# A change to a kernel

A Trainium2 kernel in raw Bass. Each change is traced through the code before it is run; then its result is given, and at the end why.

## The inputs

From the reference program:

~~~python
kernel_name = 'mk_xattn_ffn_d1_seqx_r4_236a9b'
_drawn_inputs = setup_inputs
def setup_inputs(seed: int=0):
    np.random.seed(seed)
    _w = jnp.asarray
    def _rec_inputs():
        import jax
        import jax.numpy as jnp
        _rk = jax.random.key(seed)
        x = -0.0002928 + 1 * jax.random.normal(jax.random.fold_in(_rk, 1), (2, 1024, 256), jnp.float32)
        _lenS = 1024 - jax.random.randint(jax.random.fold_in(_rk, 7), (2,), 0, max(1, 1024 // 4) + 1, jnp.int32)
        _lenS2 = 154 - jax.random.randint(jax.random.fold_in(_rk, 8), (2,), 0, max(1, 154 // 4) + 1, jnp.int32)
        _ctx_1024P = jax.random.normal(jax.random.fold_in(_rk, 11), (2, 16, 256), jnp.float32)
        _ctx_1024c = jax.random.dirichlet(jax.random.fold_in(_rk, 511), 0.3 * jnp.ones((16,), jnp.float32), (2, 154))
        _ctx_1024t = jnp.einsum('bsk,bkd->bsd', _ctx_1024c, _ctx_1024P)
        _ctx_1024t = _ctx_1024t * jax.lax.rsqrt(jnp.mean(jnp.square(_ctx_1024t)) + 1e-12) * 0.953939
        ctx_1024 = 0.000227908 + 0.99994 * (_ctx_1024t + 0.3 * jax.random.normal(jax.random.fold_in(_rk, 611), (2, 154, 256), jnp.float32))
        return (x, ctx_1024)
    x, ctx_1024 = _rec_inputs()
    def _L0_xattn_setup():
        import jax, jax.numpy as jnp
        import numpy as np
        HEADS = 16
        key = jax.random.key(seed)
        ks = jax.random.split(key, 6)
        b, n, m, dim = (2, 512, 128, 256)
        s = dim ** (-0.5)
        return {'x': jax.random.normal(ks[0], (b, n, dim), jnp.float32), 'mem': jax.random.normal(ks[1], (b, m, dim), jnp.float32), 'Wq': jax.random.normal(ks[2], (dim, dim), jnp.float32) * s, 'Wkv': jax.random.normal(ks[3], (dim, 2 * dim), jnp.float32) * s, 'Wout': jax.random.normal(ks[4], (dim, dim), jnp.float32) * s, 'bout': jnp.zeros((dim,), jnp.float32)}
    _L0_xattn_all = _L0_xattn_setup()
    _L0_xattn_in = {k: v for k, v in _L0_xattn_all.items() if k in ('Wq', 'Wkv', 'Wout', 'bout')}
    del _L0_xattn_all
    def _L0_ffn_setup():
        import jax, jax.numpy as jnp
        import numpy as np
        key = jax.random.key(seed)
        k0, k1, k2, k3 = jax.random.split(key, 4)
        B, S, D, F, E = (8, 512, 256, 512, 8)
        x = jax.random.normal(k0, (B, S, D), dtype=jnp.float32)
        Wg = jax.random.normal(k1, (D, E), dtype=jnp.float32) * 0.02
        W1 = jax.random.normal(k2, (E, D, F), dtype=jnp.float32) * 0.02
        W2 = jax.random.normal(k3, (E, F, D), dtype=jnp.float32) * 0.02
        return {'x': x, 'Wg': Wg, 'W1': W1, 'W2': W2}
    _L0_ffn_all = _L0_ffn_setup()
    _L0_ffn_in = {k: v for k, v in _L0_ffn_all.items() if k in ('Wg', 'W1', 'W2')}
    del _L0_ffn_all
    return {'x': x, 'ctx_1024': ctx_1024, 'L0_xattn_Wq': _L0_xattn_in['Wq'], 'L0_xattn_Wkv': _L0_xattn_in['Wkv'], 'L0_xattn_Wout': _L0_xattn_in['Wout'], 'L0_xattn_bout': _L0_xattn_in['bout'], 'L0_ffn_Wg': _L0_ffn_in['Wg'], 'L0_ffn_W1': _L0_ffn_in['W1'], 'L0_ffn_W2': _L0_ffn_in['W2']}
def setup_inputs(seed=0):
    import zlib
    import numpy as np
    out = dict(_drawn_inputs(seed))
    spreads = {'L0_xattn_bout': (0.0, 0.1)}
    factors = {'L0_ffn_Wg': 4.095, 'L0_ffn_W1': 3.907, 'L0_ffn_W2': 3.83}
    for name, (base, spread) in spreads.items():
        noise = np.random.default_rng([zlib.crc32(name.encode()), seed]).standard_normal(out[name].shape)
        drawn = base * np.exp(spread * noise) if base else spread * noise
        out[name] = jnp.asarray(drawn.astype(out[name].dtype))
    for name, factor in factors.items():
        out[name] = (out[name] * factor).astype(out[name].dtype)
    return out
~~~

## The kernel

This version passes the check below. Parts that the changes do not touch are left out, as marked.

~~~python
from contextlib import ExitStack
import concourse.bass as bass
from concourse import mybir
F32 = mybir.dt.float32
BF16 = mybir.dt.bfloat16
I32 = mybir.dt.int32
U32 = mybir.dt.uint32
U16 = mybir.dt.uint16
ALU = mybir.AluOpType
ACT = mybir.ActivationFunctionType
AX = mybir.AxisListType
P = 128
NB = 2
S = 1024
M = 154
D = 256
# ... lines 17 to 25 left out
T = NB * S
TT = T // P
E = 8
F = 512
FT = F // P
CAP = T // E
NS = (T + E * (P - 1)) // P + 1
# ... lines 33 to 42 left out
XW = 2 * D
RING = 4
XRING = 6
NST = 3
NS = -(-NS // RING) * RING
NS_MOST = (T // P + E // 2) // RING * RING
# ... lines 49 to 96 left out
def xattn_ffn(nc, x, ctx, Wq, Wkv, Wout, bout, Wg, W1, W2, out, rows_d, qd, kd, sums_d, recs_d, force_shift=False):
    es = ExitStack()
    with es:
        def sb(name, shape, dt=F32):
            return es.enter_context(nc.sbuf_tensor(name, shape, dt))
        def sem(name):
            return es.enter_context(nc.semaphore(name))
# ... lines 104 to 106 left out
        wts = sb("wts", [P, E * KT * F + E * FT * D])
# ... lines 108 to 110 left out
        v_all = wts[:, E * KT * F + E * FT * D - VN:].rearrange("p (b t n) -> p b t n", b=NB, t=JT)
        E_EARLY = (E * FT * D - VN) // (FT * D)
# ... lines 113 to 149 left out
        flat_t = sb("pbuf", [P, TT * XW])
# ... lines 151 to 170 left out
        before = sb("before", [P, P], BF16)
# ... lines 172 to 192 left out
        ps = es.enter_context(nc.psum_tensor("ps", [P, 4096], F32))
        def bank(i):
            return ps[:, 512 * i:512 * i + 512]
# ... lines 196 to 206 left out
        xs_in = [sem(f"xs_in{i}") for i in range(XRING)]
        sent = [sem(f"sent{i}") for i in range(RING)]
# ... lines 209 to 257 left out
        scaled = sem("scaled")
        pv_upper = sem("pv_upper")
        last_raw = sem("last_raw")
        flip_ready = sem("flip_ready")
        on_done = sem("on_done")
        back_ready = sem("back_ready")
        back_done = sem("back_done")
        wo_ready = sem("wo_ready")
        x1_done = sem("x1_done")
        xn2s_done = sem("xn2s_done")
        refined = sem("refined")
        ve2_done = sem("ve2_done")
        sqrt2_done = sem("sqrt2_done")
        mean_made = sem("mean_made")
        wgc_done = sem("wgc_done")
        woT_done = sem("woT_done")
        extra_done = sem("extra_done")
        lxT_done = sem("lxT_done")
        lx_done = sem("lx_done")
        lsub_done = sem("lsub_done")
        lexp_done = sem("lexp_done")
        probs_done = sem("probs_done")
        pt_ready = sem("pt_ready")
        cand_made = sem("cand_made")
        cmp_made = sem("cmp_made")
        cnt_done = sem("cnt_done")
        acnt_done = sem("acnt_done")
        tot_ready = sem("tot_ready")
        sel_done = sem("sel_done")
        selT_ready = sem("selT_ready")
        ind_done = sem("ind_done")
        tot_there = sem("tot_there")
        tot_done = sem("tot_done")
        n_ready = sem("n_ready")
        route_made = sem("route_made")
        size_done = sem("size_done")
        rank_ready = sem("rank_ready")
        of_tile_done = sem("of_tile_done")
        tile_v_done = sem("tile_v_done")
        row_v_done = sem("row_v_done")
        selT_read = sem("selT_read")
        gint_made = sem("gint_made")
        gate_cut = sem("gate_cut")
        gate_there = sem("gate_there")
        gate_v_done = sem("gate_v_done")
        gates_ready = sem("gates_ready")
        texp_done = sem("texp_done")
        tile_made = sem("tile_made")
        slots_ready = sem("slots_ready")
        idx_done = sem("idx_done")
        index_there = sem("index_there")
        fx_ready = sem("fx_ready")
        fx_done = sem("fx_done")
        fh_ready = sem("fh_ready")
# ... lines 312 to 317 stand in the diff
            q = [[("q", b, m, n0, 512) for n0 in range(0, S, 512)] for m in range(KT)]
            k = [[("k", b, m, a, z - a) for (a, z) in ((0, M), (M, M + 512), (M + 512, J))] for m in range(KT)]
            v = [("v", b, t) for t in range(0, JT, 2)]
            flip = [[("t", b, q4, c) for c in range(KT)] for q4 in range(2)]
            return q, k, v, flip
        q0, k0, v0, flip0 = jobs_of(0)
        q1, k1, v1, flip1 = jobs_of(1)
        JOBS = ([("c", 0), ("c", 1), k0[0][0], k0[1][0]] + flip0[0] + [k1[0][0], k1[1][0],
                q0[0][0], v0[0], k0[0][1], ("s", 0), ("w", 0)] + flip0[1]
                + [v0[1], q0[0][1], k0[0][2], q0[1][0], k0[1][1], v0[2], q0[1][1], ("g", 0), k0[1][2], v0[3]] + flip1[0]
                + [v0[4], ("l", 0), q1[0][0]] + flip1[1]
                + [k1[0][1], ("m", 0), q1[1][0], ("n", 0), q1[0][1], k1[1][1], k1[0][2], v1[0], ("o", 0), q1[1][1], ("l", 1),
                   k1[1][2], v1[1], ("m", 1), v1[2], v1[3], v1[4], ("n", 1), ("o", 1)])
        NBK = 8
        def job_bank(jn):
            return bank((jn - len(JOBS)) % NBK)
        def flipped(b, end):
            q4s = min(end - M - 1, S - 1) // 512 + 1 if end > M else 0
            return 1 + max(i for i, jn in enumerate(TR) if JOBS[jn][1] == b and (JOBS[jn][0] == "c" or JOBS[jn][2] < q4s))
        QK = [n for n, j in enumerate(JOBS) if j[0] in "qk"]
        TR = [n for n, j in enumerate(JOBS) if j[0] in "tc"]
        def pieces_until(b, m):
            return 1 + max(i for i, jn in enumerate(QK) if JOBS[jn][1] == b and JOBS[jn][2] <= m)
        VJ = [n for n, j in enumerate(JOBS) if j[0] == "v"]
        PER_HALF = 5
        PER_B = PER_HALF * KT
        def n2_col(i):
            kind, b, m, n0, w = JOBS[QK[i]]
            return b * PER_B + m * PER_HALF + (n0 // 512 if kind == "q" else S // 512 + (n0 + 512 - M) // 512)
        assert sorted(n2_col(i) for i in range(len(QK))) == list(range(len(QK)))
        def stores(slot, n):
            return len([i for i in range(n) if i % NPIECES == slot])
        work_at = [0]
        def work(n):
            a = mid[:, work_at[0]:work_at[0] + n]
            work_at[0] += n
            assert work_at[0] <= NB * NG * S
            return a
        of_tile = work(TT * NS // 2).bitcast(BF16).rearrange("p (t n) -> p t n", t=TT)
        token_v = work(2 * TT * NS // 2).bitcast(BF16).rearrange("p (t c n) -> p t c n", t=TT, c=2)
        gate_v = work(TT * 3 * NS // 2).bitcast(BF16).rearrange("p (t c n) -> p t c n", t=TT, c=3)
        in_tile = [work(RUN * P // 2).bitcast(BF16).rearrange("p (c i) -> p c i", i=RUN) for _ in range(TT // RUN)]
        xT_sb = [work(D) for _ in range(2)]
        hT_sb = [work(F) for _ in range(2)]
        y_sb = [work(D) for _ in range(RING)]
        xs_sb = [work(XW) for _ in range(XRING)]
        WTILES = list(range(QT)) + [12, 13, 14, 15, 8, 9, 10, 11]
        WBANK = [0, 1, 2, 3, 1, 7, 2, 3] + [1, 7, 2, 3] * 2
        BACK = [0, 6]
        HC = GH * HD
        on_sb = piece_f[:, 0:2 * 5 * HC].rearrange("p (a c) -> p a c", a=2)
        w2c_sb = [flat[:, FT * D * (4 + i):FT * D * (5 + i)] for i in range(2)]
        w1c_sb = [piece_f[:, i * KT * F:(i + 1) * KT * F] for i in range(2)]
# ... lines 371 to 400 left out
        r_exp = rwork(1, NS)
# ... lines 402 to 409 left out
        r_mark = rwork(1, NS)
        r_tilev = rwork(1, TT * NS // 2).bitcast(BF16).rearrange("p (t n) -> p t n", t=TT)
        gate_ps = bank(6)[:, 0:3 * TT].rearrange("p (c t) -> p c t", c=3)
        fcol_n = flat[:, QT * D:QT * D + RUN * P // 2].bitcast(BF16).rearrange("p (c i) -> p c i", i=RUN)
        none_v = flat[:, QT * D + RUN * P // 2:QT * D + RUN * P // 2 + NS].bitcast(BF16)
        r_tx = rwork(2, NS * E)
        lower_e = rwork(2, P // 2).bitcast(BF16)
        ident_2 = rwork(2, P // 2).bitcast(BF16)
        slot_tok = sb("slot_tok", [P, NS], U32)
        slot_gate = sb("slot_gate", [P, NS])
        more = sb("more", [P, 1], I32)
        r_texp = sb("r_texp", [P, NS], I32)
# ... lines 422 to 425 left out
        r_cmp = [flat[:, FT * D * 6 + i * P:FT * D * 6 + (i + 1) * P] for i in range(2 * UPPER)]
# ... lines 427 to 446 left out
        def _(sp):
# ... lines 448 to 489 left out
            def second_weights(es):
                weights(es, FT * D, w2_sb, W2, w2_in, FT)
# ... lines 492 to 558 left out
            for u in range(RING):
                sp.wait_ge(sent[u], 16 * (NS_MOST // RING))
            with sp.If(fl > 0):
                for u in range(RING):
                    sp.wait_ge(sent[u], 16 * (NS // RING))
        @blk.gpsimd
        def _(pool):
# ... lines 566 to 616 left out
            def scale(g):
                b, k, at = g // NG, g % NG // 2, GH * HD * (g % 2)
                pool.wait_ge(v_in, min(g + 4, 2 * NG))
                pool.wait_ge(packed, 16 * GH * (g + 1))
                pool.wait_ge(den_in, 16 * GH * (g + 1))
                if g + 2 < 2 * NG:
                    pool.wait_ge(mask_done, (g + 2) * ((NSTEP - 1) * GH) + (NARROW - 1) * GH)
                for n0 in range(0, S, S // SCALE_CUTS):
                    mine = pk[at:at + GH * HD, b, k, n0:n0 + S // SCALE_CUTS]
                    last = nc.gpsimd.tensor_tensor(mine, mine, den[at:at + GH * HD, n0:n0 + S // SCALE_CUTS], ALU.mult)
                last.then_inc(scaled, 1)
                pool.wait_ge(scaled, g + 1)
            for g in range(2 * NG - 1):
                if g + 2 < 2 * NG:
                    pool.wait_ge(pv_done, (g + 1) * NSTEP + 2)
                    load_v(g % 2, (g + 2) // NG, (g + 2) % NG // 2)
                if g > 0:
                    scale(g - 1)
            scale(2 * NG - 2)
            pool.wait_ge(pv_done, 2 * NG * NSTEP + 2)
            nc.gpsimd.memset(r_one, 1.0).then_inc(route_made, 1)
            nc.gpsimd.memset(r_keep, 1.0).then_inc(route_made, 1)
            nc.gpsimd.memset(r_ind[:, 0:TT], 0.0).then_inc(route_made, 1)
            nc.gpsimd.tensor_tensor(lower_e, before[:, :], prev_e[:, :], ALU.subtract).then_inc(route_made, 1)
            nc.gpsimd.memset(none_v[:, 0:NS], float(T // P)).then_inc(route_made, 1)
            nc.gpsimd.memset(none_v[:, NS:], 0.0).then_inc(route_made, 1)
            nc.gpsimd.tensor_scalar(ident_2, ident_b[:, :], 2.0, None, ALU.mult).then_inc(route_made, 1)
            nc.gpsimd.tensor_scalar(fcol_n, fcol[:, :, None].broadcast_to([P, P, RUN]), -1.0, None, ALU.mult).then_inc(route_made, 1)
            nc.gpsimd.tensor_scalar(r_mark, fcol[:, 0:NS], float(P), TO_TILES, ALU.mult, ALU.add).then_inc(route_made, 1)
            nc.gpsimd.tensor_scalar(r_tilev, fcol[:, 0:TT, None].broadcast_to([P, TT, NS]), float(P), float(T),
                                    ALU.mult, ALU.subtract).then_inc(route_made, 1)
            pool.wait_ge(route_made, 10)
            nc.gpsimd.memset(r_keep.rearrange("p (t e) -> p t e", e=E)[:, :, 0:1], 0.0).then_inc(route_made, 1)
            nc.gpsimd.tensor_scalar(lower_e, lower_e, 1.0 / TT, None, ALU.mult).then_inc(route_made, 1)
            for half in range(2):
                pool.wait_ge(cand_made, 1 + UPPER * half)
                for n, w in enumerate(WEIGHTS[half]):
                    if n + 1 < UPPER:
                        for j in range(1, 3):
                            nc.gpsimd.tensor_scalar(r_cmp[2 * n + j - 1], r_key[half], 1.0 / w, (3 - j) / 4.0, ALU.mult,
                                                    ALU.add).then_inc(cmp_made, 1)
            pool.wait_ge(gint_made, 1)
            gate = r_gint.bitcast(F32)
            nc.gpsimd.tensor_copy(r_gs[:, 0, :], gate).then_inc(gate_cut, 1)
            pool.wait_ge(gate_cut, 1)
            nc.gpsimd.tensor_tensor(r_gate, gate, r_gs[:, 0, :], ALU.subtract).then_inc(gate_cut, 1)
            pool.wait_ge(gate_cut, 2)
            nc.gpsimd.tensor_copy(r_gs[:, 1, :], r_gate).then_inc(gate_cut, 1)
            pool.wait_ge(gate_cut, 3)
            nc.gpsimd.tensor_tensor(r_gs[:, 2, :], r_gate, r_gs[:, 1, :], ALU.subtract).then_inc(gate_cut, 1)
            pool.wait_ge(idx_done, 1)
            pool.wait_ge(rows_sent, 16 * 2 * (TT // 4))
            def take(k):
                pool.sem_inc(index_there, 1)
                pool.indirect_dma_start(xs_sb[k % XRING], None, rows_d[:, :], bass.IndirectOffsetOnAxis(slot_tok[:, k:k + 1], 0),
# ... lines 672 to 686 stand in the diff
            fl = pool.value_load(more[0:1, 0:1], min_val=0, max_val=1)
            with pool.If(fl > 0):
                for k in range(NS_MOST, NS):
                    take(k)
                for k in range(NS_MOST, NS):
                    give(k)
        @blk.scalar
        def _(act):
            def root(c):
                act.wait_ge(ve_done, c + 1)
                nc.scalar.activation(rstd[:, 4 * c:4 * c + 4], ve[:, 4 * c:4 * c + 4], ACT.Sqrt).then_inc(sqrt_done, 1)
            act.wait_ge(ones_made, 1)
            nc.scalar.activation(warm[:, 0:1], ones_b[0:1, 0:1], ACT.Sqrt)
            act.dma_start(ctx_sb[:, :, 0, :], ctx[:, 0:P, :].rearrange("b p d -> p b d")).then_inc(ctx_in, 16)
            act.dma_start(ctx_sb[0:M - P, :, 1, :], ctx[:, P:M, :].rearrange("b p d -> p b d")).then_inc(ctx_in, 16)
            root(0)
            nqk = nt = 0
            part_due = None
            def square(i):
                w = JOBS[QK[i]][4]
                act.wait_ge(hi_done, i + 1)
                if i >= NSQ:
                    act.wait_ge(norm_done, i - NSQ + 1)
                nc.scalar.activation(sq[:, i % NSQ, 0:w], piece[:, i % NPIECES, 0, 0:w], ACT.Square).then_inc(sq_done, 1)
            for jn, job in enumerate(JOBS):
                if job[0] in "nosgm":
                    continue
                act.wait_ge(proj_ready, jn + 1)
                bk, b = job_bank(jn), job[1]
                if job[0] == "t":
                    q4, k = job[2], job[3]
                    nc.scalar.copy(xcT[:, b, k, M + 512 * q4:M + 512 * q4 + 512], bk).then_inc(tr_done, 1)
                    nt += 1
                    if nt == KT:
                        root(1)
                elif job[0] == "w":
                    nc.scalar.copy(woT, bk.rearrange("p (k n) -> p k n", k=KT)).then_inc(woT_done, 1)
                elif job[0] == "l":
                    nc.scalar.copy(lxT, bk[:, 0:S // 4]).then_inc(lxT_done, 1)
                elif job[0] == "c":
                    nc.scalar.copy(xcT[:, b, :, 0:M], bk[:, 0:KT * M].rearrange("p (k n) -> p k n", k=KT)).then_inc(tr_done, 1)
                elif job[0] == "v":
                    nc.scalar.copy(v_all[:, b, job[2]:job[2] + 2, :], bk.rearrange("p (t n) -> p t n", t=2)).then_inc(vcopy_done, 1)
                else:
                    w, sl = job[4], nqk % NPIECES
                    if nqk >= NPIECES:
                        act.wait_ge(qk_out[sl], 16 * (nqk // NPIECES))
                    nc.scalar.copy(piece[:, sl, 0, 0:w], bk[:, 0:w]).then_inc(hi_done, 1)
                if part_due is not None:
                    square(part_due)
                    part_due = None
                if job[0] in "qk":
                    part_due = nqk
# ... lines 740 to 767 left out
            def take_back(n, half):
                act.wait_ge(back_ready, n + 1)
                nc.scalar.copy(pk[GH * HD:P, 1, 1, 512 * half:512 * half + 512],
                               bank(BACK[half])[GH * HD:P, :]).then_inc(back_done, 1)
# ... lines 772 to 784 left out
            act.sem_inc(fx_done, 2)
            act.sem_inc(fg_done, 2)
# ... lines 787 to 817 left out
            def ffn_x(k):
                act.wait_ge(fx_ready, k + 1)
                act.wait_ge(fh_ready, k + 1)
                nc.scalar.copy(xT_sb[k % 2], bank(k % 2)[:, 0:D]).then_inc(fx_done, 1)
            def ffn_h(k):
                act.wait_ge(fh_ready, k + 1 + 2)
                act.wait_ge(fy_ready, k + 1)
                nc.scalar.activation(hT_sb[k % 2], bank(2 + k % 2), ACT.Gelu).then_inc(fg_done, 1)
            def tiles(k0, k1):
# ... lines 827 to 830 left out
                for k in range(k0, k1):
                    ffn_h(k)
                    if k0 < k < k1 - 1:
                        ffn_x(k + 1)
                    if k + 2 < k1:
                        ffn_w(k + 2)
            tiles(0, NS_MOST)
            fl = act.value_load(more[0:1, 0:1], min_val=0, max_val=1)
            with act.If(fl > 0):
                tiles(NS_MOST, NS)
        @blk.tensor
        def _(pe):
            pe.sem_inc(exp_done, NST)
            pe.sem_inc(pv_done, 2)
            pe.sem_inc(fh_ready, 2)
            pe.sem_inc(fy_ready, 2)
# ... lines 847 to 1070 left out
            def wout(n):
                t, b = WTILES[n], WTILES[n] // QT
                at = t % QT * P
                for k in range(KT):
                    last = nc.tensor.matmul(bank(WBANK[n])[:, 0:D + E], pk[:, b, k, at:at + P], wout_sb[:, k, :],
# ... lines 1076 to 1084 left out
            def flip(n, half):
                pe.wait_ge(last_raw, n + 1)
                for i in range(4):
                    at = (4 * half + i) * P
                    last = nc.tensor.transpose(bank(4 + half)[:, i * P:(i + 1) * P], raw[:, at:at + P], ident[:, :])
                last.then_inc(flip_ready, 1)
            def back(n, half):
                pe.wait_ge(on_done, n + 1)
                for i in range(4):
                    last = nc.tensor.transpose(bank(BACK[half])[:, i * P:(i + 1) * P], on_sb[:, half, i * HC:(i + 2) * HC], ident[:, :])
# ... lines 1095 to 1116 left out
            def keep_running(n):
                for _ in range(n):
                    nc.tensor.matmul(bank(4)[:, 0:P], ones_b[:, :], same_e[:, :], start=True, stop=True)
            keep_running(72)
            pe.wait_ge(probs_done, 1)
            nc.tensor.transpose(bank(0)[:, 0:P], r_probs, ident[:, :]).then_inc(pt_ready, 1)
            keep_running(12)
            for i in range(ROUNDS):
                at = bank(1 + i % 2)[:, 0:3]
# ... lines 1126 to 1132 left out
            at = bank(5)[:, 0:1]
            nc.tensor.matmul(at, ones_b[:, :], offset_b[:, 3:4], start=True, stop=False, skip_group_check=True)
            pe.wait_ge(acnt_done, ROUNDS + 1)
            nc.tensor.matmul(at, same_h[:, :], lt_n[:, 0:1], start=False, stop=False, skip_group_check=True)
            pe.wait_ge(cnt_done, ROUNDS + 1)
            nc.tensor.matmul(at, same_h[:, :], eq_n[:, 0:1], start=False, stop=False, skip_group_check=True)
            nc.tensor.matmul(at, prev_e[:, :], eq_n[:, 0:1], start=False, stop=True, skip_group_check=True).then_inc(tot_ready, 1)
            keep_running(9)
            pe.wait_ge(sel_done, 1)
            nc.tensor.matmul(bank(6)[:, 0:P], r_sel, ident_2, start=True, stop=True).then_inc(selT_ready, 1)
            keep_running(18)
            pe.wait_ge(ind_done, 1)
            nc.tensor.matmul(bank(2)[:, 0:P], r_ind[:, TT:], ones_b[:, :], start=True, stop=True).then_inc(tot_there, 1)
            rank = bank(1)[:, 0:TE]
            nc.tensor.matmul(rank, before[:, :], r_ind[:, TT:], start=True, stop=False, skip_group_check=True)
            nc.tensor.matmul(rank, unbefore, r_ind[:, 0:TE], start=False, stop=False, skip_group_check=True)
            pe.wait_ge(tot_done, 1)
            nc.tensor.matmul(bank(0)[:, 0:1], same_s[:, :], r_tot[:, 0:1], start=True, stop=True)
            nc.tensor.matmul(bank(0)[:, E:2 * E], r_tot, same_s[:, 0:TE:TT], start=True, stop=True).then_inc(n_ready, 1)
            nc.tensor.matmul(rank, r_tot, prev_s, start=False, stop=False, skip_group_check=True)
            keep_running(6)
            pe.wait_ge(size_done, 1)
            nc.tensor.matmul(rank, r_size, lower_e, start=False, stop=True, skip_group_check=True).then_inc(rank_ready, 1)
            keep_running(28)
            pe.wait_ge(tile_v_done, 1)
            nc.tensor.matmul(bank(3)[:, 0:2 * NS], ones_b[:, :], none_v, start=True, stop=False, skip_group_check=True)
            pe.wait_ge(row_v_done, 1)
            for t in range(TT):
                pe.wait_ge(tile_made, t // RUN + 1)
                last = nc.tensor.matmul(bank(3)[:, 0:2 * NS], in_tile[t // RUN][:, :, t % RUN],
                                        token_v[:, t, :, :].rearrange("p c n -> p (c n)"), start=False, stop=(t == TT - 1),
                                        skip_group_check=True)
            last.then_inc(slots_ready, 1)
            keep_running(36)
            pe.wait_ge(gate_v_done, 1)
            for t in range(TT):
                last = nc.tensor.matmul(bank(5)[:, 0:3 * NS], in_tile[t // RUN][:, :, t % RUN],
                                        gate_v[:, t, :, :].rearrange("p c n -> p (c n)"), start=(t == 0), stop=(t == TT - 1))
            last.then_inc(gates_ready, 1)
            keep_running(28)
            def ffn_xt(k):
                pe.wait_ge(xs_in[k % XRING], 16 * (k // XRING + 1))
                pe.wait_ge(fx_done, k + 1)
                for kk in range(KT):
                    last = nc.tensor.transpose(bank(k % 2)[:, kk * P:(kk + 1) * P], xs_sb[k % XRING][:, kk * P:(kk + 1) * P],
                                               ident[:, :])
                last.then_inc(fx_ready, 1)
            def ffn_w1(k, chunks=range(FT)):
                pe.wait_ge(fw_done, k + 1)
                pe.wait_ge(fx_done, k + 1 + 2)
                pe.wait_ge(fg_done, k + 1)
                for c in chunks:
                    for kk in range(KT):
                        last = nc.tensor.matmul(bank(2 + k % 2)[:, c * P:(c + 1) * P],
                                                w1c_sb[k % 2][:, kk * F + c * P:kk * F + (c + 1) * P],
# ... lines 1188 to 1201 stand in the diff
                if k0 == 0:
                    keep_running(6)
                ffn_w1(k0, range(FT - 2))
                ffn_xt(k0 + 1)
                ffn_w1(k0, range(FT - 2, FT))
                for k in range(k0, k1):
                    if k + 1 < k1:
# ... lines 1209 to 1215 stand in the diff
                tiles(NS_MOST, NS)
        @blk.vector
        def _(v):
            steps = [0]
            def seq(ins):
                steps[0] += 1
                ins.then_inc(dve_step, 1)
                v.wait_ge(dve_step, steps[0])
            v.sem_inc(fy_done, 2)
            for pa in range(2):
                v.sem_inc(mx_done[pa], 2)
            nc.vector.memset(xcT[:, :, :, J:JP], 0.0).then_inc(pad_done, 1)
            def count(ins):
                steps[0] += 1
                ins.then_inc(dve_step, 1)
            def statistics(t, src):
                seq(nc.vector.bn_stats(stats[:, t, :], src))
                nc.vector.bn_aggr(mv[:, t, :], stats[:, t, :]).then_inc(dve_step, 1)
                steps[0] += 1
            def variances(c, done):
                v.wait_ge(dve_step, steps[0])
                nc.vector.tensor_scalar_add(ve[:, 4 * c:4 * c + 4], mv[:, 4 * c:4 * c + 4, 1], EPS).then_inc(done, 1)
            def refine(c, rooted):
                a, w = rstd[:, 4 * c:4 * c + 4], nt1[:, 4 * c:4 * c + 4]
                v.wait_ge(rooted, c + 1)
                seq(nc.vector.reciprocal(a, a))
                seq(nc.vector.scalar_tensor_tensor(w, a, -0.5, a, ALU.mult, ALU.mult))
                seq(nc.vector.tensor_tensor(w, w, ve[:, 4 * c:4 * c + 4], ALU.mult))
                seq(nc.vector.scalar_tensor_tensor(a, w, 1.5, a, ALU.add, ALU.mult))
            def scale_rows(tiles, src, dst, done):
                for t in tiles:
                    nc.vector.tensor_scalar(dst(t), src(t), mv[:, t, 0:1], rstd[:, t:t + 1],
                                            ALU.subtract, ALU.mult).then_inc(done, 1)
            def normalise(c, rooted, src, dst, done):
                refine(c, rooted)
                scale_rows(range(4 * c, 4 * c + 4), src, dst, done)
            def stats_of(c):
                for t in range(4 * c, 4 * c + 4):
                    if t == 0:
                        v.wait_ge(x_first, 16)
                    elif t in (2, 4, 8, 12):
                        v.wait_ge(x_in[c], 16)
                    nc.vector.bn_stats(stats[:, t, :], xres[:, t, :]).then_inc(dve_step, 1)
                    steps[0] += 1
            def means_of(c):
                v.wait_ge(dve_step, steps[0])
                for t in range(4 * c, 4 * c + 4):
                    nc.vector.bn_aggr(mv[:, t, :], stats[:, t, :]).then_inc(dve_step, 1)
                    steps[0] += 1
                variances(c, ve_done)
            def stats_in(c):
                stats_of(c)
                means_of(c)
# ... lines 1269 to 1312 left out
            def order_constants():
                indices(None, 0)
                seq(nc.vector.tensor_scalar(before[:, :], fcol[:, :], frow[:, 0:1], None, ALU.is_gt))
                seq(nc.vector.tensor_tensor(prev_e[:, :], before[:, :], same_e[:, :], ALU.mult))
# ... lines 1317 to 1324 left out
            def count_constants():
                seq(nc.vector.tensor_scalar(same_h[:, :], same_e[:, :], -0.5, None, ALU.mult))
                seq(nc.vector.tensor_scalar(unbefore, before[:, :], -1.0, None, ALU.mult))
# ... lines 1328 to 1336 left out
            def count_over(b):
# ... lines 1338 to 1342 left out
                seq(nc.vector.tensor_tensor(bnd[:, 2 * KT:3 * KT], peaks[:, :, 0], peaks[:, :, 1], ALU.mult))
                nc.vector.tensor_scalar(bnd[:, 3 * KT:4 * KT], bnd[:, 2 * KT:3 * KT], limit, 0.0, ALU.is_gt, ALU.add,
# ... lines 1345 to 1349 left out
            def centre_gates():
# ... lines 1351 to 1353 left out
                nc.vector.tensor_tensor(wgc[:, :, 0:E], wg_sb[:, :, :], job_bank(jn)[:, None, 0:E].broadcast_to([P, KT, E]),
                                        ALU.add).then_inc(wgc_done, 1)
            def fold_gates():
# ... lines 1357 to 1360 left out
                seq(nc.vector.tensor_tensor(std1, ve[:, :], rstd[:, :], ALU.mult))
            def first_logits(b):
# ... lines 1363 to 1366 left out
                seq(nc.vector.tensor_tensor(mine.rearrange("p (c i) e -> p c i e", i=2),
                                            job_bank(jn)[:, 0:2 * P].rearrange("p (i c e) -> p c i e", i=2, c=4)[:, :, :, 0:E],
                                            std1[:, b * QT:(b + 1) * QT].rearrange("p (c i) -> p c i", i=2)[:, :, :, None]
                                            .broadcast_to([P, 4, 2, E]), ALU.mult))
                nc.vector.tensor_tensor(mine, mine, bw[:, None, :].broadcast_to([P, QT, E]), ALU.add).then_inc(lx_done, 1)
            def add_bias(n):
                if n == 0:
                    v.wait_ge(bias_in, 16)
                nc.vector.tensor_tensor(xres[:, 2 * n:2 * n + 2, :], xres[:, 2 * n:2 * n + 2, :],
                                        bias[:, None, :].broadcast_to([P, 2, D]), ALU.add).then_inc(biased, 1)
# ... lines 1377 to 1442 left out
            def masks(g0):
# ... lines 1444 to 1446 left out
                for s in range(1, NSTEP):
# ... lines 1448 to 1455 left out
                    for r in range(GH):
                        v.wait_ge(exp_done, (g0 * NSTEP + s) * GH + r + 1 + NST)
                        for (t, q0, c0) in STEPS[s]:
                            if t == SHORT:
                                if r == GH - 1:
                                    a = pbuf[:, s % 2, r, c0:c0 + SHORT_KEYS]
                                    last = nc.vector.scalar_tensor_tensor(a, a, 3.0e38, seen_short[:, 0:SHORT_KEYS], ALU.min, ALU.mult)
# ... lines 1463 to 1468 left out
                            last = nc.vector.scalar_tensor_tensor(a, a, 3.0e38, seen[:, off:off + w], ALU.min, ALU.mult)
# ... lines 1470 to 1491 left out
            def x1_row(n):
                t = WTILES[n]
                v.wait_ge(wo_ready, n + 1)
                nc.vector.tensor_tensor(xe[:, t, :], xe[:, t, :], bank(WBANK[n])[:, 0:D + E], ALU.add).then_inc(x1_done, 1)
# ... lines 1496 to 1516 left out
            def divide(n, half):
                v.wait_ge(flip_ready, n + 1)
                src = bank(4 + half).rearrange("p (g c) -> p g c", c=VC)
                seq(nc.vector.reciprocal(rec[:, half, :], src[:, :, HD]))
                nc.vector.tensor_tensor(on_sb[:, half, HC:].rearrange("p (g d) -> p g d", d=HD), src[:, :, 0:HD],
                                        rec[:, half, :, None].broadcast_to([P, 4 * GH, HD]), ALU.mult).then_inc(on_done, 1)
# ... lines 1523 to 1559 left out
            seq(nc.vector.scalar_tensor_tensor(nt1[:, :], rstd[:, :], -0.5, rstd[:, :], ALU.mult, ALU.mult))
            seq(nc.vector.tensor_tensor(nt1[:, :], nt1[:, :], ve[:, :], ALU.mult))
            seq(nc.vector.scalar_tensor_tensor(rstd[:, :], nt1[:, :], 1.5, rstd[:, :], ALU.add, ALU.mult))
            nc.vector.tensor_tensor(pr, pr, rstd[:, :, None].broadcast_to([P, TT, E]), ALU.mult).then_inc(lsub_done, 1)
            nc.vector.scalar_tensor_tensor(shift2[:, :], mv[:, :, 0], -1.0, rstd[:, :], ALU.mult, ALU.mult).then_inc(refined, 1)
# ... lines 1565 to 1567 left out
            nc.vector.scalar_tensor_tensor(pr, pr, 0.5, r_max[:, :, None].broadcast_to([P, TT, E]),
                                           ALU.mult, ALU.mult).then_inc(probs_done, 1)
            v.wait_ge(pt_ready, 1)
            bits = bank(0)[:, 0:P].bitcast(I32)
            seq(nc.vector.tensor_scalar(r_int, bits, LOW, None, ALU.logical_shift_right))
            nc.vector.tensor_scalar(r_key[0], r_int, 0.5, None, ALU.add).then_inc(cand_made, 1)
            v.wait_ge(cand_made, 1)
            i = 0
            for half, weights in enumerate(WEIGHTS):
                if half == 1:
                    nc.vector.scalar_tensor_tensor(r_key[1], r_key[0], cand[:, :], r_low, ALU.subtract, ALU.add).then_inc(cand_made, 1)
                    v.wait_ge(cand_made, i + 1)
                for n, w in enumerate(weights):
                    for j in range(1, 3):
                        if n == 0:
                            last = nc.vector.tensor_scalar(r_junk[j], r_key[half], j * w, 0.0, ALU.is_ge, ALU.add,
                                                           accum_out=cnt_d[:, j - 1:j])
                        else:
                            v.wait_ge(cmp_made, 2 * (i - 1 - half) + j)
                            last = nc.vector.tensor_scalar(r_junk[j], r_cmp[2 * (n - 1) + j - 1], cand[:, :], 0.0, ALU.is_ge, ALU.add,
                                                           accum_out=cnt_d[:, j - 1:j])
                    last.then_inc(cnt_done, 1)
                    if i == 0:
                        seq(nc.vector.tensor_scalar(r_int, bits, (1 << LOW) - 1, None, ALU.bitwise_and))
                        seq(nc.vector.tensor_scalar(r_low, r_int, 0.5 / (1 << LOW), 0.25 + 0.25 / (1 << LOW), ALU.mult, ALU.add))
                    if n:
                        count(nc.vector.tensor_scalar(nxt[:, :], cand[:, :], 4.0, -2.25, ALU.mult, ALU.add))
# ... lines 1595 to 1597 left out
                    moved = nc.vector.tensor_scalar(ndig[:, :], bank(1 + i % 2)[:, 0:3], float(CAP) - 0.5, nxt[:, :] if n else 0.75,
                                                    ALU.is_ge, ALU.add, accum_out=cand[:, :])
# ... lines 1600 to 1607 left out
            nc.vector.tensor_scalar(r_eq, r_cmp[2 * (ROUNDS - UPPER) - 1], cand[:, :], 0.0, ALU.is_equal, ALU.add,
                                    accum_out=eq_n[:, 0:1]).then_inc(cnt_done, 1)
            v.wait_ge(cnt_done, ROUNDS + 1)
            seq(nc.vector.tensor_tensor_scan(r_scan, r_one, r_eq, 0.0, ALU.mult, ALU.add))
            v.wait_ge(acnt_done, ROUNDS + 1)
            seq(nc.vector.scalar_tensor_tensor(r_order, r_side, APART, r_scan, ALU.mult, ALU.add))
            v.wait_ge(tot_ready, ROUNDS + 1)
            nc.vector.tensor_scalar(r_sel, r_order, bank(5)[:, 0:1], float(CAP), ALU.add, ALU.is_le).then_inc(sel_done, 1)
            v.wait_ge(selT_ready, 1)
            held3 = r_held.rearrange("p (t e) -> p t e", e=E)
            peak3 = r_peak.rearrange("p (t e) -> p t e", e=E)
            t3 = r_tmp.rearrange("p (e t) -> p t e", e=E)
            nc.vector.tensor_tensor(held3.bitcast(I32), bank(6)[:, 0:P].rearrange("p (e t) -> p t e", e=E).bitcast(I32), pr.bitcast(I32),
                                    ALU.bitwise_or).then_inc(selT_read, 1)
            v.wait_ge(selT_read, 1)
            seq(nc.vector.tensor_tensor_scan(r_peak, r_keep, r_held, 0.0, ALU.mult, ALU.max))
            nc.vector.tensor_tensor(r_ind3[:, 1:, :], peak3.rearrange("p t e -> p e t"),
                                    peak3[:, :, E - 1:E].rearrange("p t e -> p e t").broadcast_to([P, E, TT]), ALU.is_equal).then_inc(ind_done, 1)
            v.wait_ge(ind_done, 1)
            count(nc.vector.tensor_tensor(r_hot, r_ind[:, TT:], r_ind[:, 0:TE], ALU.subtract))
            v.wait_ge(tot_there, 1)
            nc.vector.tensor_copy(r_tot, bank(2)[:, 0:P]).then_inc(tot_done, 1)
            v.wait_ge(tot_done, 1)
            nc.vector.tensor_scalar(r_gint, peak3[:, :, E - 1].bitcast(I32), (1 << 30) - 1, None, ALU.bitwise_and).then_inc(gint_made, 1)
            v.wait_ge(n_ready, 1)
            seq(nc.vector.tensor_scalar(r_base, bank(0)[:, 0:1], P / 2 - 0.5, TO_TILES, ALU.add, ALU.add))
            nc.vector.tensor_scalar(r_size, zeros_b[:, :], r_base, TO_TILES, ALU.add, ALU.subtract).then_inc(size_done, 1)
            v.wait_ge(size_done, 1)
            count(nc.vector.tensor_scalar(r_nt, bank(0)[:, E:2 * E], P / 2 - 0.5, TO_TILES, ALU.add, ALU.add))
            v.wait_ge(rank_ready, 1)
            seq(nc.vector.tensor_tensor(r_tmp, bank(1)[:, 0:TE], r_hot, ALU.mult))
            seq(nc.vector.reduce_sum(r_pos, t3, AX.X))
            seq(nc.vector.tensor_scalar(r_up, r_pos, -(P / 2 - 0.5), TO_TILES, ALU.add, ALU.add))
            nc.vector.tensor_tensor(of_tile, r_up[:, :, None].broadcast_to([P, TT, NS]), r_mark[:, None, :].broadcast_to([P, TT, NS]),
                                    ALU.is_equal).then_inc(of_tile_done, 1)
            seq(nc.vector.scalar_tensor_tensor(r_lo, r_up, TO_TILES, r_pos, ALU.subtract, ALU.subtract))
            v.wait_ge(of_tile_done, 1)
            nc.vector.tensor_tensor(token_v[:, :, 0, :], of_tile, r_tilev, ALU.mult).then_inc(tile_v_done, 1)
            for i in range(TT // RUN):
                nc.vector.tensor_tensor(in_tile[i], fcol_n, r_lo[:, None, RUN * i:RUN * (i + 1)].broadcast_to([P, P, RUN]),
                                        ALU.is_equal).then_inc(tile_made, 1)
            seq(nc.vector.tensor_scalar(r_nt, r_nt, TO_TILES, 1.0 / P, ALU.subtract, ALU.mult))
            count(nc.vector.tensor_tensor_scan(r_end, r_one[:, 0:E], r_nt, 0.0, ALU.mult, ALU.add))
            v.wait_ge(slots_ready, 1)
            with nc.allow_low_precision(reason="sums of two whole numbers, at most 2 * T"):
                nc.vector.tensor_reduce(slot_tok[:, :], bank(3)[:, 0:2 * NS].rearrange("p (c n) -> p n c", c=2), AX.X,
                                        ALU.add).then_inc(idx_done, 1)
            v.wait_ge(dve_step, steps[0])
            tx = r_tx.rearrange("p (j e) -> p j e", e=E)
            seq(nc.vector.tensor_tensor(tx, r_end[:, None, :].broadcast_to([P, NS, E]),
                                        fcol[:, 0:NS, None].broadcast_to([P, NS, E]), ALU.is_le))
            seq(nc.vector.reduce_sum(r_exp, tx, AX.X))
            nc.vector.tensor_scalar(r_texp[:, :], r_exp, float(E - 1), None, ALU.min).then_inc(texp_done, 1)
            nc.vector.tensor_scalar(more[:, :], r_end[:, E - 1:E], float(NS_MOST), None, ALU.is_gt).then_inc(texp_done, 1)
            v.wait_ge(gate_there, 1)
            nc.vector.tensor_tensor(gate_v, of_tile[:, :, None, :].broadcast_to([P, TT, 3, NS]),
                                    gate_ps.rearrange("p c t -> p t c")[:, :, :, None].broadcast_to([P, TT, 3, NS]), ALU.mult).then_inc(gate_v_done, 1)
            v.wait_ge(gates_ready, 1)
            seq(nc.vector.tensor_scalar(slot_gate[:, :], bank(5)[:, 0:NS], 2.0, None, ALU.mult))
# ... lines 1667 to 1679 stand in the diff
                nc.vector.tensor_copy(w2c_sb[k % 2], w2_sb[:, bass.ds(e * (FT * D), FT * D)]).then_inc(fv_done, 1)
            def tiles(k0, k1):
# ... lines 1682 to 1688 stand in the diff
            v.wait_ge(rows_sent, 16 * 2 * (TT // 4))
            v.wait_ge(texp_done, 2)
            tiles(0, NS_MOST)
            v.wait_ge(texp_done, 2)
            fl = v.value_load(more[0:1, 0:1], min_val=0, max_val=1)
            with v.If(fl > 0):
                tiles(NS_MOST, NS)
_INS = ["x", "ctx_1024", "L0_xattn_Wq", "L0_xattn_Wkv", "L0_xattn_Wout", "L0_xattn_bout",
        "L0_ffn_Wg", "L0_ffn_W1", "L0_ffn_W2"]
_OUTS = [((NB, S, D), "float32")]
_SCRATCH = [("token_rows", (T, XW), F32),
            ("q_cut", (NB, KT, 3, P, S), BF16),
            ("k_cut", (NB, KT, 3, P, J), BF16),
            ("sums", (NB * NG, GH, S), F32),
            ("reciprocals", (NB * NG, GH, S), F32)]
def kernel(**inputs):
    import numpy as _np
    import concourse.bacc as _bacc
    from concourse.bass_utils import run_bass_kernel_spmd as _run
    nc = _bacc.Bacc("TRN2", target_bir_lowering=False, num_devices=1)
    arrays, args = {}, []
    for name in _INS:
        a = _np.ascontiguousarray(inputs[name])
        arrays[f"in_{name}"] = a
        args.append(nc.dram_tensor(f"in_{name}", a.shape, mybir.dt.from_np(a.dtype), kind="ExternalInput").ap())
    for i, (shape, dtype) in enumerate(_OUTS):
        args.append(nc.dram_tensor(f"out_{i}", shape, mybir.dt.from_np(_np.dtype(dtype)), kind="ExternalOutput").ap())
    for name, shape, dtype in _SCRATCH:
        args.append(nc.dram_tensor(name, shape, dtype, kind="Internal").ap())
    xattn_ffn(nc, *args)
    r = _run(nc, [arrays], core_ids=[0])
    return r.results[0]["out_0"]
~~~

## The check

Each version is built for the chip and then run in the instruction-level simulator with its race detector on. The run must end, and the outputs must be finite and agree with the reference within bounds. A version can fail by a data race, a semaphore race, a deadlock, NaN or inf, wrong values, a read of memory that it has not written, or a refusal by the build. The simulator fills memory that was never written with NaN and refuses most reads of bytes that still belong to an earlier tile.

## Change 1, to the kernel above

~~~diff
--- before.py
+++ after.py
@@ -312,6 +312,8 @@
         fg_done = sem("fg_done")
         fw_done = sem("fw_done")
         fv_done = sem("fv_done")
+        fy_first = sem("fy_first")
+        y_first = sem("y_first")
         fy_ready = sem("fy_ready")
         fy_done = sem("fy_done")
         def jobs_of(b):
@@ -672,15 +674,17 @@
                                         bounds_check=T - 1, oob_is_err=False).then_inc(xs_in[k % XRING], 16)
             out_rows = out.rearrange("b s d -> (b s) d")
             def give(k):
+                pool.sem_inc(index_there, 1)
+                if k in (NS_MOST - 1, NS - 1):
+                    pool.wait_ge(y_first, 1 if k == NS_MOST - 1 else 2)
                 pool.wait_ge(fy_done, k + 1 + 2)
-                pool.sem_inc(index_there, 1)
                 pool.indirect_dma_start(out_rows, bass.IndirectOffsetOnAxis(slot_tok[:, k:k + 1], 0), y_sb[k % RING], None,
                                         bounds_check=T - 1, oob_is_err=False).then_inc(sent[k % RING], 16)
             for k in range(XRING):
                 take(k)
             for k in range(NS_MOST):
-                pool.wait_ge(fy_done, k + 1 + 2)
                 if k + XRING < NS_MOST:
+                    pool.wait_ge(fy_done, k + 1 + 2)
                     take(k + XRING)
                 give(k)
             pool.wait_ge(texp_done, 2)
@@ -1188,14 +1192,16 @@
                                                 xT_sb[k % 2][:, kk * P:(kk + 1) * P], start=(kk == 0), stop=(kk == KT - 1))
                 if c == FT - 1:
                     last.then_inc(fh_ready, 1)
-            def ffn_w2(k):
+            def ffn_w2(k, cuts=1):
                 pe.wait_ge(fv_done, k + 1)
                 pe.wait_ge(fg_done, k + 1 + 2)
                 pe.wait_ge(fy_done, k + 1)
-                for kk in range(FT):
-                    last = nc.tensor.matmul(bank(6 + k % 2)[:, 0:D], hT_sb[k % 2][:, kk * P:(kk + 1) * P],
-                                            w2c_sb[k % 2][:, kk * D:(kk + 1) * D], start=(kk == 0), stop=(kk == FT - 1))
-                last.then_inc(fy_ready, 1)
+                w = D // cuts
+                for a in range(0, D, w):
+                    for kk in range(FT):
+                        last = nc.tensor.matmul(bank(6 + k % 2)[:, a:a + w], hT_sb[k % 2][:, kk * P:(kk + 1) * P],
+                                                w2c_sb[k % 2][:, kk * D + a:kk * D + a + w], start=(kk == 0), stop=(kk == FT - 1))
+                    last.then_inc(fy_ready if a + w == D else fy_first, 1)
             pe.wait_ge(texp_done, 2)
             def tiles(k0, k1):
                 ffn_xt(k0)
@@ -1209,7 +1215,7 @@
                         ffn_w1(k + 1)
                     if k + 2 < k1:
                         ffn_xt(k + 2)
-                    ffn_w2(k)
+                    ffn_w2(k, 2 if k == k1 - 1 else 1)
             tiles(0, NS_MOST)
             fl = pe.value_load(more[0:1, 0:1], min_val=0, max_val=1)
             with pe.If(fl > 0):
@@ -1667,13 +1673,19 @@
             for part in range(1, 3):
                 seq(nc.vector.scalar_tensor_tensor(slot_gate[:, :], bank(5)[:, part * NS:(part + 1) * NS], 2.0, slot_gate[:, :],
                                                    ALU.mult, ALU.add))
-            def ffn_y(k):
-                v.wait_ge(fy_ready, k + 1 + 2)
+            def ffn_y(k, lasts=0):
+                a = 0
                 v.wait_ge(xs_in[k % XRING], 16 * (k // XRING + 1))
                 if k >= RING:
                     v.wait_ge(sent[k % RING], 16 * (k // RING))
-                nc.vector.scalar_tensor_tensor(y_sb[k % RING], bank(6 + k % 2)[:, 0:D], slot_gate[:, k:k + 1],
-                                               xs_sb[k % XRING][:, D:XW], ALU.mult, ALU.add).then_inc(fy_done, 1)
+                if lasts:
+                    a = D // 2
+                    v.wait_ge(fy_first, lasts)
+                    nc.vector.scalar_tensor_tensor(y_sb[k % RING][:, 0:a], bank(6 + k % 2)[:, 0:a], slot_gate[:, k:k + 1],
+                                                   xs_sb[k % XRING][:, D:D + a], ALU.mult, ALU.add).then_inc(y_first, 1)
+                v.wait_ge(fy_ready, k + 1 + 2)
+                nc.vector.scalar_tensor_tensor(y_sb[k % RING][:, a:], bank(6 + k % 2)[:, a:D], slot_gate[:, k:k + 1],
+                                               xs_sb[k % XRING][:, D + a:XW], ALU.mult, ALU.add).then_inc(fy_done, 1)
             def ffn_v(k):
                 e = v.value_load(r_texp[0:1, k:k + 1], min_val=0, max_val=E - 1)
                 v.wait_ge(fy_ready, k + 1)
@@ -1682,7 +1694,7 @@
                 for k in range(k0, k0 + 2):
                     ffn_v(k)
                 for k in range(k0, k1):
-                    ffn_y(k)
+                    ffn_y(k, 0 if k < k1 - 1 else 1 if k1 == NS_MOST else 2)
                     if k + 2 < k1:
                         ffn_v(k + 2)
             v.wait_ge(w2_in, 16 * E)
~~~

### Trace

1. The diff, hunk by hunk.
   - Semaphores: `fy_first` and `y_first` are added.
   - Pool `give`: `pool.sem_inc(index_there, 1)` moves ahead of the waits, and a wait on `y_first` is added for k = NS_MOST-1 and k = NS-1.
   - Pool main loop: the `fy_done` wait now stands only in front of a `take`.
   - PE `ffn_w2`: a `cuts` argument splits the D columns of `bank(6 + k % 2)`. The first cut increments `fy_first`, the last `fy_ready`.
   - PE `tiles`: the last tile of each call uses two cuts.
   - DVE `ffn_y`: with `lasts` set, two instructions replace one. The first reads bank columns 0:128 after `fy_first`; the second reads 128:256 after `fy_ready`. The `fy_ready` wait moves below the `xs_in` and `sent` waits.
   - DVE `tiles`: passes 0, 1 or 2 as `lasts`.

2. Constants. T = 2048 and E = 8, so NS = (2048 + 8*127)//128 + 1 = 23 + 1 = 24, and rounding to RING = 4 leaves 24. NS_MOST = (16 + 4)//4*4 = 20. The cut tiles are therefore k = 19 and, in the conditional part, k = 23. Both have odd k, so both use bank 7.

3. Is a semaphore count wrong? Tile 19 gives `fy_first` one increment from the PE and `y_first` one from DVE. DVE waits `fy_first` >= 1 and Pool waits `y_first` >= 1. Tile 23 makes both 2, and the waits ask for 2. `fy_ready` and `fy_done` still get one increment per tile over their starting 2: tile 19 brings each to 22, and the waits `k + 1 + 2` ask for 22. Each new semaphore has one incrementing engine, so no other increment can meet these waits.

4. Does the reordered DVE wait close a cycle? At k = 19 DVE waits `xs_in[1]` >= 16*4 and `sent[3]` >= 16*4. Slot 1 of the input ring is filled for k = 1, 7, 13, 19, giving 64. Slot 3 of the output ring is sent for k = 3, 7, 11, 15, giving 64, and `give(15)` needs `fy_done` >= 18, which `ffn_y(15)` has already supplied. The fill of tile 19 is `take(19)`, issued at Pool's k = 13 after `fy_done` >= 16. Neither depends on tile 19's product, so nothing waits in a circle.

5. Is a Pool wait lost? For k = 0..13 the loop waits `fy_done` >= k + 3 and then takes k + 6; slot k % 6 has been read by then. For k = 14..19 the loop's wait is gone, but `give(k)` itself holds `pool.wait_ge(fy_done, k + 1 + 2)` before its DMA. At k = 19 it also waits `y_first` >= 1, so both halves of `y_sb[3]` are written. The conditional takes of 20..23 go to slots 2..5, last held by tiles 14..17, whose `fy_done` was waited on by their gives. The earlier `sem_inc(index_there, 1)` has no printed waiter; any reader of it is in left-out lines.

6. Are the split operands right? With w = 128, cut a = 0 writes columns 0:128 from `w2c_sb[1][:, kk*256 : kk*256+128]`, and a = 128 writes 128:256 from `kk*256+128 : kk*256+256`. Every `kk` from 0 to 3 is included, and `hT_sb` is sliced as before. On DVE, `xs_sb[1][:, D:D + a]` is 256:384 and `[:, D + a:XW]` is 384:512, matching y columns 0:128 and 128:256. With `lasts` = 0, `a` = 0 gives the old single instruction. Values and shapes agree.

7. Does the second `start=True` damage the first half? By the Trainium skill's PSUM page, the first-matmul flag clears the written bits of the whole 2 KiB bank over the written quadrants, not its data. Columns 0:128 already hold all four accumulated products when cut 1 begins, and no later matmul in the cut adds to them. The sum stays intact.

8. Who else is in bank 7 between `fy_first` and `fy_ready`? On the PE, the matmul with a = 0, kk = 3 carries `last.then_inc(fy_ready if a + w == D else fy_first, 1)`. The next PE instruction is the matmul with a = 128, kk = 0 into `bank(7)[:, 128:256]`, with no wait in front of it: the three waits of `ffn_w2` stand above the loop. Four matmuls over all 128 partitions follow.

9. On DVE, `v.wait_ge(fy_first, lasts)` releases exactly when kk = 3 of the first cut completes. The next instruction reads `bank(6 + k % 2)[:, 0:a]`, which is bank 7, all four quadrants. Only the later `v.wait_ge(fy_ready, k + 1 + 2)` orders DVE behind the second cut, and it stands after this read. In the other direction, the PE waits on neither `y_first` nor `fy_done` between the cuts. The read and the four writes are unordered both ways.

10. Do disjoint columns save it? The Trainium skill's PSUM page says a collision is judged by bank and 32-partition quadrant, and that a TensorE write with a VectorE read raises it even for disjoint columns; the hardware does not arbitrate. Both accesses cover partitions 0..127 of bank 7, so no quadrant differs. One bank is 512 fp32 columns, and `bank(i)` is `ps[:, 512 * i:512 * i + 512]`, so columns 0:128 and 128:256 cannot be in different banks.

11. Could timing keep them apart in practice? The second cut has four fp32 matmuls of 128 columns queued directly behind the signal, while DVE has nothing left to wait for but `fy_first`, its other waits being earlier. Overlap is the purpose of the split, and no printed line prevents it. It occurs at tile 19 on every run, independent of whether `more` is set.

12. Remaining reuse. Bank 7 is next written at k = 21, if at all, after `fy_done` >= 22, meaning tile 19's second DVE instruction is done. The DVE queue is strict FIFO, so the first half's read precedes it. `w2c_sb[1]` and `hT_sb[1]` are freed by `fy_ready`, carried by the last matmul; the skill has matmuls complete in program order, so both cuts are finished. No further conflict appears here.

13. Weighing. Counts, ring slots, operands and waits on SBUF all close, and nothing suggests a deadlock or wrong layout. The one open place is the read of bank 7 columns 0:128 at tile 19 beside PE writes to columns 128:256 of the same bank and quadrants. It is met on every schedule that lets the PE run on. The forecast is a data race in the form of a PSUM bank conflict; the remaining doubt is whether the race detector judges by bank or only by bytes.

Verdict before the run: it fails with a data race (chance of passing: 23 in 100).

### Result

The version failed with a data race.

~~~text
PsumBankConflict: PSUM bank conflict (core 0): DVE READ(ps) and the earlier PE WRITE(ps) both use PSUM bank 7, partitions 0-31, and nothing orders them: the earlier instruction is PE instruction #3503 and engine DVE is only synchronized with PE instructions through #3499.
Prior Instruction I-8156 :  PE Matmult out=[dt.float32@ps_set+3712:[[4096, 128], [1, 128]]] in=[dt.float32@pbuf_set+6016:[[8192, 128], [1, 128]], dt.float32@mid_set+3584:[[8192, 128], [1, 128]]] start_tensor_calc=False stop_tensor_calc=True tile_size=(128, 128) tile_position=(0, 0)  update:S[fy_ready]++1
Current Instruction I-11003 : DVE TensorScalarPtr wait:S[fy_first]>=1 out=[dt.float32@mid_set+4480:[[8192, 128], [1, 128]]] in=[dt.float32@ps_set+3584:[[4096, 128], [1, 128]], dt.float32@slot_gate_set+19:[[24, 128], [1, 1]], dt.float32@mid_set+5504:[[8192, 128], [1, 128]]] op0=AluOpType.mult reverse0=False op1=AluOpType.add reverse1=False apply_transpose=False is_tensor_scalar_addr=False is_scalar_tensor_tensor=True is_tensor_tensor_scan=False negate_second_output=False  update:S[y_first]++1
~~~

## Trying a fix

Steps 8 to 10 found this fault: DVE reads offset 3584, bank 7 column 0, after `fy_first` (PE through #3499), while PE #3503 writes offset 3712, column 128. The halves need separate banks; bank 4, used by `keep_running`, is idle by then and keeps the overlap.

~~~diff
--- before.py
+++ after.py
@@ -1200,5 +1200,5 @@
                 for a in range(0, D, w):
                     for kk in range(FT):
-                        last = nc.tensor.matmul(bank(6 + k % 2)[:, a:a + w], hT_sb[k % 2][:, kk * P:(kk + 1) * P],
+                        last = nc.tensor.matmul(bank(6 + k % 2 if a + w == D else 4)[:, a:a + w], hT_sb[k % 2][:, kk * P:(kk + 1) * P],
                                                 w2c_sb[k % 2][:, kk * D + a:kk * D + a + w], start=(kk == 0), stop=(kk == FT - 1))
                     last.then_inc(fy_ready if a + w == D else fy_first, 1)
@@ -1682,5 +1682,5 @@
                     a = D // 2
                     v.wait_ge(fy_first, lasts)
-                    nc.vector.scalar_tensor_tensor(y_sb[k % RING][:, 0:a], bank(6 + k % 2)[:, 0:a], slot_gate[:, k:k + 1],
+                    nc.vector.scalar_tensor_tensor(y_sb[k % RING][:, 0:a], bank(4)[:, 0:a], slot_gate[:, k:k + 1],
                                                    xs_sb[k % XRING][:, D:D + a], ALU.mult, ALU.add).then_inc(y_first, 1)
                 v.wait_ge(fy_ready, k + 1 + 2)
~~~

The first half now lives in bank 4 and the second in bank 7, so the early read shares no bank with the second cut. The last `keep_running` writes of bank 4 precede it on the PE. Tile 23 reuses bank 4 only after `fy_done` >= 24, past tile 19's read. Counts and columns are unchanged. The remaining risk is the moved `index_there` increment and Pool's final gives, which the failed run may not have reached. Chance of passing: 88 in 100.

The patched version passed the check.

The pass confirms that tile 19's early read and the second cut no longer meet in one bank, and that the moved `index_there` increment and Pool's last gives satisfy the check; the patched version was not run on a chip. That bank 4 is idle at tile 19 rests partly on left-out lines, and the check reports no conflict there. The patch cures the fault, adds no wait and keeps the split with its room for overlap. Tile 23 is cut the same way, but the result does not show whether its conditional part ran.

## Why change 1 failed

The rule is from the Trainium skill's PSUM page: two engines may not access one PSUM bank and 32-partition quadrant at once, and disjoint columns do not help. Before the change, `fy_ready` came only from the last matmul of the tile, so DVE read the bank after all the writes, and the PE's wait on `fy_done` held back the next use of it. A chip is exposed too: the page says that the hardware does not arbitrate, raises `PSUM_COLLISION`, and that colliding reads mostly return wrong data.

The trace in hindsight. The forecast was right. Steps 8 to 10 decided it and hold. The result settles the doubt in step 13: between two engines in PSUM the checker judges by bank and 32-partition quadrant, not by bytes. Step 5 left the readers of `index_there` to left-out lines, and the patched version passes with that increment where the change put it. The patched version also keeps the waits, counts and column ranges of steps 3 to 6; only the bank of the first half differs.

To carry over. When a matmul output is split so that another engine can read the first part early, check that the part still being written lies in another PSUM bank or other quadrants, or that a wait orders the read and those writes; disjoint columns of one bank are not enough.
